# Four residual layers: convolutional attention, channel attention, selective scan, depthwise convolution

A Trainium2 kernel in raw Bass, and a series of changes to it. Each change is traced through the code, then its result is given.

The kernel normalises the image and runs four layers over channel-packed SBUF buffers taken from one arena tensor, with tensor writing all matmul results into the eight PSUM banks of `ps`. Layer 0 walks 16 strips of eight rows: tensor builds base features, vector and tensor do the depthwise taps, and scalar moves results out of PSUM for a Gram matrix that gpsimd sums into `gacc`. Layer 2 runs a 16-state scan in four chunks of 1024 columns per channel tile: tensor broadcasts B and C rows, scalar computes the exponentials, vector scans, and tensor sums the states in `py`. Each engine has its own instruction stream, and hand-written semaphores order the work between engines inside a block. Several counters receive starting increments, so that the first trips of a loop pass waits on buffers that are still free.

## The inputs

The reference program's inputs, by name, type and shape:

~~~text
x: float32 [2, 192, 64, 64]
L0_conv_w_qkv: float32 [576, 192]
L0_conv_w_dw3: float32 [576, 1, 3, 3]
L0_conv_w_dw5: float32 [576, 1, 5, 5]
L0_conv_w_dw7: float32 [576, 1, 7, 7]
L0_conv_w_pconv: float32 [576, 1728]
L0_conv_w_proj: float32 [192, 192]
L0_conv_temperature: float32 [8, 1, 1]
L0_conv_attn_scales: float32 [3]
L1_conv_w_qkv: float32 [576, 192]
L2_conv_W_proj: float32 [416, 192]
L2_conv_b_proj: float32 [416]
L2_conv_A_log: float32 [192, 16]
L2_conv_D: float32 [192]
L2_conv_dt_bias: float32 [192]
L2_conv_W_out: float32 [192, 192]
L2_conv_b_out: float32 [192]
L3_conv_w: float32 [192, 1, 7, 7]
L3_conv_b: float32 [192]
~~~

## The kernel

This version passes the check below. Parts that the changes do not touch are left out, as marked.

~~~python
import concourse.bass as bass
from concourse import mybir
from contextlib import ExitStack
F32 = mybir.dt.float32
BF16 = mybir.dt.bfloat16
ALU = mybir.AluOpType
ACT = mybir.ActivationFunctionType
AX = mybir.AxisListType.X
B, C, H, W = 2, 192, 64, 64
HW = H * W
HC = C // 2
QKV = 3 * C
HEADS, HD = 8, 24
HH = HC // HD
EPS_GN = 1e-5
BH = 2 * B
NT = 3
NTT, NG, CG = 3, 3, 64
R = 8
NS = H // R
RB = R + 6
PW_ = W + 6
PX = R * W
KS = [3, 5, 7]
TAPS = [k * k for k in KS]
NTAP = sum(TAPS)
SLOTS = 28
TSL = 6
KT = 15
KG75, KG3 = 9, 12
OPS = NTT * NTAP + NG * TSL
N_STATE = 16
CH = 1024
ROWS_V = 40
def depthwise_plan():
    def chain(src, ktile, taps):
        return [(src, ktile, n == 0, dy, dx, w) for n, (dy, dx, w) in enumerate(taps)]
    def tile(t):
        cs, w0 = [], 0
# ... lines 40 to 53 left out
PLAN = depthwise_plan()
LAST = {}
PREV = []
for _n, _o in enumerate(PLAN):
    PREV.append(LAST.get(_o[1], 0))
    LAST[_o[1]] = _n + 1
SRC_LAST = {}
for _n, _o in enumerate(PLAN):
    SRC_LAST[_o[0]] = _n + 1
class Arena:
# ... lines 64 to 93 left out
def linear(nc, out, wa, wc, o0, t, src, n0, n):
    last = None
    if t < 2:
        lo = 64 * t
        nc.tensor.matmul(out, wa[:, o0:o0 + 128], src[:, t, n0:n0 + n], start=True, stop=False)
        return nc.tensor.matmul(out, wc[lo:lo + 64, o0:o0 + 128], src[lo:lo + 64, 2, n0:n0 + n], start=False, stop=True)
    for b in range(B):
        lo = 64 * b
        nc.tensor.matmul(out[lo:lo + 64], wa[:, o0 + 128:o0 + 192], src[:, b, n0:n0 + n], start=True, stop=False)
        last = nc.tensor.matmul(out[lo:lo + 64], wc[lo:lo + 64, o0 + 128:o0 + 192], src[lo:lo + 64, 2, n0:n0 + n],
                                start=False, stop=True)
    return last
def build(nc, inp, out):
    with ExitStack() as ctx:
        SIZE = 53100
        mem = ctx.enter_context(nc.sbuf_tensor("mem", [128, SIZE], F32))
        ps = ctx.enter_context(nc.psum_tensor("ps", [128, 8, 512], F32))
        n_sem = [0]
        def sem(name):
            n_sem[0] += 1
            return ctx.enter_context(nc.semaphore(f"{name}_{n_sem[0]}"))
        def dram(name, shape):
            return nc.dram_tensor(name, shape, F32).ap()
# ... lines 117 to 136 left out
def group_norm(nc, sem, ar, ps, inp, x_dram, layer, ident, xnp=None, xt=None, padded=None):
# ... lines 138 to 169 left out
    with nc.Block() as block:
        @block.sync
        def _(sp):
            for t in range(NT):
                for p0, b, c0, n in pieces(t):
                    sp.dma_start(xt[p0:p0 + n, t, :], x_dram[b, c0:c0 + n, :]).then_inc(loaded[t], 16)
            if layer == 0:
                sp.dma_start(ident, inp["ident"]).then_inc(consts, 16)
            sp.dma_start(gm, inp["gmat"]).then_inc(consts, 16)
            if xnp is not None:
# ... lines 180 to 185 left out
                for t in range(NT):
                    sp.wait_ge(normed[t], 1)
                    for p0, b, c0, n in pieces(t):
                        sp.dma_start(xnp[b, c0:c0 + n, 3:H + 3, :].rearrange("c r w -> c (r w)"),
                                     xt[p0:p0 + n, t, :]).then_inc(stored, 16)
                        n_st += 1
# ... lines 192 to 232 left out
        def _(pe):
            pe.wait_ge(consts, 32 if layer == 0 else 16)
            pe.wait_ge(stat_done, 1)
            for t in range(NT):
                last = linear(nc, ps[:, t, 0:2], gm[:, 0:192], gm[:, 192:384], 0, t, mv, 0, 2)
            last.then_inc(averaged, 1)
        @block.scalar
        def _(act):
            act.wait_ge(ready, 1)
            nc.scalar.activation(sd, var, ACT.Sqrt).then_inc(rooted, 1)
            act.wait_ge(chain, NT * 8 + NT + 1 + 4 + 7)
            nc.scalar.activation(dest(2), source(2), ACT.Identity, bias=nb[:, 2:3],
                                 scale=rs[:, 2:3]).then_inc(normed[2], 1)
def layer0_conv(nc, sem, ar, ps, inp, xnp, ident, gacc, attn_w, xin, x1):
# ... lines 247 to 271 left out
    xs_loaded = sem("l0_strip_loaded")
    xs_used = sem("l0_strip_used")
    base_sum = sem("l0_base_in_psum")
    base_out = sem("l0_base_in_sbuf")
# ... lines 276 to 278 left out
    acc_done = sem("l0_pconv_done")
    qkv_out = sem("l0_qkv_in_sbuf")
    gram_sum = sem("l0_gram_in_psum")
    gram_out = sem("l0_gram_in_sbuf")
    gram_add = sem("l0_gram_added")
    ORDER = {("T", 0): 0, ("G", 0): 1, ("T", 1): 2, ("G", 1): 3, ("G", 2): 4, ("T", 2): 5}
    def buf(kind, n):
        return (baseT if kind == "T" else baseG)[:, n, :].rearrange("p (r w) -> p r w", r=RB)
    with nc.Block() as block:
        @block.sync
        def _(sp):
            for dst, name in ((wbase[0:HC], "wbase"), (wt, "wt"), (wg3, "wg3"), (wd, "wd"), (mask2, "mask2"), (pw, "pw")):
                sp.dma_start(dst, inp[name]).then_inc(weights, 16)
            for b in range(B):
                with sp.Fori(0, NS) as s:
                    i = s + NS * b
                    sp.wait_ge(xs_used, i)
                    sp.dma_start(xs[0:HC], xnp[b, :, bass.ds(s * R, RB), :].rearrange("(h p) r w -> p h (r w)", h=2)
                                 ).then_inc(xs_loaded, 16)
        @block.gpsimd
        def _(pool):
            nc.gpsimd.memset(baseT, 0.0).then_inc(cleared, 1)
            nc.gpsimd.memset(baseG, 0.0).then_inc(cleared, 1)
            nc.gpsimd.memset(gacc, 0.0).then_inc(gcleared, 1)
            pool.wait_ge(weights, 96)
            for g in range(NG):
                nc.gpsimd.tensor_tensor(
                    diag[:, g * SLOTS:(g + 1) * SLOTS, :].rearrange("p s (u c) -> p (s u) c", u=2),
                    mask2.unsqueeze(1).to_broadcast([128, 2 * SLOTS, CG]),
                    wd[:, g * SLOTS:(g + 1) * SLOTS, :].rearrange("p s u -> p (s u)").unsqueeze(2).to_broadcast([128, 2 * SLOTS, CG]),
                    ALU.mult).then_inc(diag_ready, 1)
            pool.wait_ge(gcleared, 1)
            for b in range(B):
                with pool.Fori(0, NS) as s:
                    i = s + NS * b
                    pool.wait_ge(gram_out, i + 1)
                    nc.gpsimd.tensor_tensor(gacc[0:HC, 2 * b:2 * b + 2, :], gacc[0:HC, 2 * b:2 * b + 2, :],
                                            gtmp[0:HC], ALU.add).then_inc(gram_add, 1)
                    pool.wait_ge(gram_add, i + 1)
        @block.vector
        def _(dve):
            dve.sem_inc(dw_ops, OPS)
            dve.wait_ge(weights, 96)
            def strip(i):
                for n, (src, ktile, first, r0, c0, w) in enumerate(PLAN):
                    if src[1] == 0 and src[0] == "T" and n == 0 or n and PLAN[n - 1][0] != src:
                        dve.wait_ge(base_out, 6 * i + ORDER[src] + 1)
                    x = buf(*src)[:, r0:r0 + R, c0:c0 + W]
                    o = slot(ktile).rearrange("p (r w) -> p r w", r=R)
                    if first:
                        ins = nc.vector.tensor_scalar(o, x, (wt if src[0] == "T" else wg3)[:, w:w + 1], None, ALU.mult)
                    else:
                        dve.wait_ge(dw_ops, OPS * (i + 1) + PREV[n])
                        ins = nc.vector.scalar_tensor_tensor(out=o, in0=x, scalar=(wt if src[0] == "T" else wg3)[:, w:w + 1],
                                                             in1=o, op0=ALU.mult, op1=ALU.add)
                    ins.then_inc(dw_ops, 1)
            with dve.Fori(0, B * NS) as s:
                strip(s)
        @block.scalar
        def _(act):
            act.wait_ge(cleared, 2)
            def base_copy(i, kind, n):
                act.wait_ge(base_sum, 6 * i + ORDER[kind, n] + 1)
                act.wait_ge(dw_ops, OPS * i + SRC_LAST[kind, n])
                src = psb[:, :, 0:RB // 2 * W].rearrange("p a (r w) -> p a r w", w=W)
                if kind == "T":
                    dst = buf(kind, n)[:, :, 3:3 + W].rearrange("p (a r) w -> p a r w", a=2)
                    nc.scalar.copy(dst, src).then_inc(base_out, 1)
                else:
                    d0 = buf(kind, n)[0:CG, :, 3:3 + W].rearrange("p (a r) w -> p a r w", a=2)
                    d1 = buf(kind, n)[CG:128, :, 2:2 + W].rearrange("p (a r) w -> p a r w", a=2)
                    nc.scalar.copy(d0, src[0:CG])
                    nc.scalar.copy(d1, src[CG:128]).then_inc(base_out, 1)
            def group_copy(i3, g):
                act.wait_ge(gdw_sum, i3)
                nc.scalar.copy(slot(KG75 + g), psd).then_inc(gdw_out, 1)
            def body(b, s, last):
# ... lines 356 to 360 left out
                base_copy(i, "T", 2)
                group_copy(3 * i + 3, 2)
                if not last:
                    base_copy(i + 1, "T", 0)
                    base_copy(i + 1, "G", 0)
                    group_copy(3 * i + 4, 0)
                act.wait_ge(acc_done, i + 1)
                nc.scalar.copy(qk, psa[:, :, 0:2 * C])
                k0 = 4 * s + 4 * NS * b
                nc.scalar.copy(vt[:, bass.ds(k0, 4), 0:128], psa[:, :, 2 * C:512])
                nc.scalar.copy(vt[:, bass.ds(k0, 4), 128:192], psv).then_inc(qkv_out, 1)
                act.wait_ge(gram_sum, i + 1)
                act.wait_ge(gram_add, i)
                nc.scalar.copy(gtmp[0:HC, :, 0:2 * HC], psb[0:HC, 0, 0:4 * HC].rearrange("p (a c) -> p a c", a=2))
                nc.scalar.copy(gtmp[0:HC, :, 2 * HC:3 * HC], psb[0:HC, 1, 0:2 * HC].rearrange("p (a c) -> p a c", a=2)
                               ).then_inc(gram_out, 1)
            base_copy(0, "T", 0)
            base_copy(0, "G", 0)
            group_copy(1, 0)
            with act.Fori(0, NS) as s:
                body(0, s, False)
            with act.Fori(0, NS - 1) as s:
                body(1, s, False)
            body(1, NS - 1, True)
        @block.tensor
        def _(pe):
            def base(i, kind, n):
                m = 6 * i + ORDER[kind, n]
                pe.wait_ge(base_out, m)
                if (kind, n) == ("T", 1):
                    pe.wait_ge(gram_out, i)
                if (kind, n) == ("T", 0):
                    pe.wait_ge(xs_loaded, 16 * (i + 1))
                o0 = (n if kind == "T" else NTT + n) * 128
                for h in range(2):
                    for a in range(2):
                        ins = nc.tensor.matmul(psb[:, a, 0:RB // 2 * W], wbase[0:HC, h, o0:o0 + 128],
                                               xs[0:HC, h, a * RB // 2 * W:(a + 1) * RB // 2 * W],
                                               start=(h == 0), stop=(h == 1))
                ins.then_inc(base_sum, 1)
            def group_depthwise(i, g, m):
                pe.wait_ge(base_out, 6 * i + ORDER["G", g] + 1)
                pe.wait_ge(gdw_out, m)
# ... lines 404 to 408 left out
            def pconv(k, first=False, last=False):
                d = slot(k)
                for p in range(4):
                    nc.tensor.matmul(psa[:, p, :], d[:, 128 * p:128 * p + 128], pw[:, k, 0:512], start=first, stop=last)
                    ins = nc.tensor.matmul(psv[:, p, :], d[:, 128 * p:128 * p + 128], pw[:, k, 512:QKV],
                                           start=first and p == 0, stop=last, skip_group_check=True)
                return ins
            def tiles(i, ks):
                for k in ks:
                    pe.wait_ge(dw_ops, OPS * (i + 1) + LAST[k])
                    ins = pconv(k, last=(k == 8))
                return ins
            def gram(i):
                pe.wait_ge(qkv_out, i + 1)
                for p in range(4):
                    for h in range(2):
                        sel = qk[:, p, :].rearrange("p (a c) -> p a c", a=2)[:, :, h * HC:(h + 1) * HC]
                        nc.tensor.matmul(psb[0:HC, 0, 2 * HC * h:2 * HC * (h + 1)].rearrange("p (a c) -> p a c", a=2),
                                         qk[:, p, h * HC:(h + 1) * HC], sel,
                                         start=(p == 0 and h == 0), stop=(p == 3), skip_group_check=True)
                        ks = qk[:, p, C + h * HC:C + (h + 1) * HC]
                        ins = nc.tensor.matmul(psb[0:HC, 1, HC * h:HC * (h + 1)], ks, ks,
                                               start=(p == 0 and h == 0), stop=(p == 3), skip_group_check=True)
                ins.then_inc(gram_sum, 1)
            def body(i, last):
                pe.wait_ge(gdw_out, 3 * i + 1)
                pe.wait_ge(qkv_out, i)
                pconv(KG75, first=True)
                base(i, "T", 1)
                base(i, "G", 1)
                base(i, "G", 2)
                group_depthwise(i, 1, 3 * i + 1)
                base_t2 = base(i, "T", 2)
                pe.wait_ge(base_out, 6 * i + 6)
                pe.sem_inc(xs_used, 1)
                pe.wait_ge(gdw_out, 3 * i + 2)
                pconv(KG75 + 1)
                tiles(i, [0, 1, 2, KG3, KG3 + 1, KG3 + 2])
                group_depthwise(i, 2, 3 * i + 2)
                if not last:
                    base(i + 1, "T", 0)
                    base(i + 1, "G", 0)
                pe.wait_ge(gdw_out, 3 * i + 3)
                pconv(KG75 + 2)
                tiles(i, [3, 4, 5])
                if not last:
                    group_depthwise(i + 1, 0, 3 * i + 3)
                tiles(i, [6, 7, 8]).then_inc(acc_done, 1)
                gram(i)
            pe.wait_ge(weights, 96)
            base(0, "T", 0)
            base(0, "G", 0)
            pe.wait_ge(diag_ready, NG)
            group_depthwise(0, 0, 0)
            with pe.Fori(0, NS) as s:
                body(s, False)
            with pe.Fori(0, NS - 1) as s:
                body(s + NS, False)
            body(2 * NS - 1, True)
    ar.at = loop_at
    attention(nc, sem, ar, ps, inp, ident, gacc, attn_w, 0)
    m0 = ar.take(BH, C)
# ... lines 471 to 482 left out
    with nc.Block() as block:
# ... lines 484 to 489 left out
        def _(sp):
            sp.dma_start(wp[0:HC], inp["wproj0"]).then_inc(wp_loaded, 16)
            for i in range(B * NS):
                j = i % 2
                if i >= 2:
                    sp.wait_ge(o_st, 16 * (i - 1))
                b, s = i // NS, i % NS
                sp.dma_start(xr[0:HC, 2 * j:2 * j + 2, :],
                             xin[b, :, s * PX:(s + 1) * PX].rearrange("(h p) n -> p h n", h=2)).then_inc(x_loaded[j], 16)
                if i >= 1:
                    store(sp, i - 1)
            store(sp, B * NS - 1)
            sp.wait_ge(o_st, 16 * B * NS)
        @block.tensor
        def _(pe):
            pe.wait_ge(wp_loaded, 16)
            for bh in range(BH):
                ins = nc.tensor.matmul(ps[0:HC, bh, 0:C], attn_w[0:HC, bh, :], wp[0:HC, bh % 2, :], start=True, stop=True)
            ins.then_inc(m_sum, 1)
            pe.wait_ge(m_out, 1)
# ... lines 510 to 530 left out
        def _(act):
            act.wait_ge(m_sum, 1)
            nc.scalar.copy(m0[0:HC], ps[0:HC, 0:BH, 0:C]).then_inc(m_out, 1)
            for i in range(B * NS):
                act.wait_ge(v_sum, i + 1)
                if i >= 2:
                    act.wait_ge(o_sum, i - 1)
                nc.scalar.copy(vs[0:HC, 2 * (i % 2):2 * (i % 2) + 2, :], ps[0:HC, 2 * (i % 2):2 * (i % 2) + 2, :]
                               ).then_inc(v_out, 1)
        @block.vector
        def _(dve):
            for i in range(B * NS):
                j = i % 2
                dve.wait_ge(o_sum, i + 1)
                dve.wait_ge(x_loaded[j], 16 * (i // 2 + 1))
                nc.vector.tensor_tensor(xr[0:HC, 2 * j:2 * j + 2, :], ps[0:HC, 4 + 2 * j:6 + 2 * j, :],
                                        xr[0:HC, 2 * j:2 * j + 2, :], ALU.add).then_inc(o_add, 1)
def attention(nc, sem, ar, ps, inp, ident, gacc, attn_w, layer):
# ... lines 549 to 554 left out
    sc = ar.take(BH, HC)
    bm = ar.take(HH)
    a = ar.take(BH, HD)
    e = ar.take(BH, HD)
# ... lines 559 to 578 left out
    P_ = slice(0, HC)
    def bc(v, shape):
        return v.to_broadcast(shape)
    with nc.Block() as block:
        @block.sync
        def _(sp):
            sp.dma_start(bm[P_], inp["head_mask"]).then_inc(consts, 16)
            sp.dma_start(temp[P_], inp["temperature_rows"]).then_inc(consts, 16)
            sp.dma_start(scl[P_], inp["scales_rows"]).then_inc(consts, 16)
            sp.dma_start(tri[P_], inp["tri"]).then_inc(consts, 16)
        @block.tensor
        def _(pe):
            pe.wait_ge(diag_k, 1)
            nc.tensor.matmul(ps[P_, 0, 0:BH * HC], ones[P_, :], dg[P_].rearrange("p a c -> p (a c)"),
                             start=True, stop=True).then_inc(bcast, 1)
        @block.scalar
        def _(act):
            act.wait_ge(sums, 1)
            nc.scalar.activation(nrm[P_], ssq[P_], ACT.Sqrt).then_inc(roots, 1)
            act.wait_ge(centred, 1)
            nc.scalar.activation(e[P_], em[P_], ACT.Exp).then_inc(exped, 1)
        @block.vector
        def _(dve):
# ... lines 602 to 606 left out
            V = nc.vector
# ... lines 608 to 620 left out
            step(V.tensor_tensor(sc[P_].rearrange("p b (h j) -> p b h j", h=HH), sc[P_].rearrange("p b (h j) -> p b h j", h=HH),
                                 bc(bm[P_].unsqueeze(1).unsqueeze(3), [HC, BH, HH, HD]), ALU.mult))
            step(V.tensor_reduce(a[P_], sc[P_].rearrange("p b (h j) -> p b j h", h=HH), AX, ALU.add))
            step(V.tensor_tensor(a[P_], a[P_], bc(rcp[P_, 0, :].unsqueeze(2), [HC, BH, HD]), ALU.mult))
# ... lines 625 to 642 left out
            parts = [HD // 2, HD * 2 // 3, HD * 3 // 4] if layer == 0 else [HD]
            for k, top in enumerate(parts):
                if layer == 0:
                    step(V.tensor_scalar(em[P_], rank[P_], float(top), None, ALU.is_lt))
# ... lines 647 to 657 left out
            for b in range(BH):
                step(V.tensor_tensor(attn_w[P_, b, :].rearrange("p (h j) -> p h j", h=HH),
                                     bc(wsum[P_, b, :].unsqueeze(1), [HC, HH, HD]),
                                     bc(bm[P_].unsqueeze(2), [HC, HH, HD]), ALU.mult))
def residual_block(nc, sem, ps, tag, res_dram, out_dram, xr, linear_of, bias=None):
    NP = NT * 2
# ... lines 664 to 672 left out
    with nc.Block() as block:
        def store(sp, i):
            t, n0 = i // 2, (i % 2) * 2048
            sp.wait_ge(added, 4 * (i + 1))
            for p0, b, c0, n in pieces(t):
                sp.dma_start(out_dram[b, c0:c0 + n, n0:n0 + 2048], xr[p0:p0 + n, i % 2, :]).then_inc(stored, 16)
        @block.sync
        def _(sp):
            for i in range(NP):
                t, n0 = i // 2, (i % 2) * 2048
                if i >= 2:
                    sp.wait_ge(stored, 16 * after[i - 2])
                for p0, b, c0, n in pieces(t):
                    sp.dma_start(xr[p0:p0 + n, i % 2, :], res_dram[b, c0:c0 + n, n0:n0 + 2048]).then_inc(loaded[i % 2], 16)
                if i >= 1:
                    store(sp, i - 1)
            store(sp, NP - 1)
            sp.wait_ge(stored, 16 * after[-1])
        @block.tensor
        def _(pe):
            for m in range(NP * 4):
                if m >= 8:
                    pe.wait_ge(added, m - 7)
                linear_of(ps[:, m % 8, :], m // 8, (m % 8) * 512).then_inc(summed, 1)
        @block.vector
        def _(dve):
            need = [0, 0]
            for m in range(NP * 4):
                i = m // 4
                if m % 4 == 0:
                    need[i % 2] += 16 * len(pieces(i // 2))
                    dve.wait_ge(loaded[i % 2], need[i % 2])
                dve.wait_ge(summed, m + 1)
                x = xr[:, i % 2, (m % 4) * 512:(m % 4) * 512 + 512]
                if bias is None:
                    ins = nc.vector.tensor_tensor(x, ps[:, m % 8, :], x, ALU.add)
                else:
                    ins = nc.vector.scalar_tensor_tensor(out=x, in0=ps[:, m % 8, :], scalar=bias[:, m // 8:m // 8 + 1],
                                                         in1=x, op0=ALU.add, op1=ALU.add)
                ins.then_inc(added, 1)
def layer1(nc, sem, ar, ps, inp, x1, x2, ident, gacc, attn_w):
# ... lines 714 to 717 left out
    SRC = [0, 2, 1]
    NB = HW // 128
# ... lines 720 to 736 left out
    with nc.Block() as block:
        @block.sync
        def _(sp):
            sp.dma_start(wqk[:, 0, :], inp["w1qk"][0:128, :]).then_inc(wload, 16)
            sp.dma_start(wqk[0:64, 1, :], inp["w1qk"][128:192, :]).then_inc(wload, 16)
            sp.dma_start(wv[0:HC], inp["w1v"]).then_inc(wload, 16)
        @block.tensor
        def _(pe):
            for k in range(NB + 1):
# ... lines 746 to 751 left out
                if k >= 1:
                    j = k - 1
                    pe.wait_ge(tout, j + 1)
                    for b in range(B):
                        for rb, x0, _, n in parts(b):
                            ins = nc.tensor.matmul(ps[0:n, 2 + rb, C * b:C * b + C], xt[:, j % 2, x0:x0 + n],
                                                   xt[:, j % 2, C * b:C * b + C],
                                                   start=(j == 0 and b == 0), stop=(j == NB - 1), skip_group_check=True)
                    if j == NB - 1:
                        ins.then_inc(xxsum, 1)
            pe.wait_ge(wload, 48)
            pe.wait_ge(xxout, 2)
            for b in range(B):
                for rb, _, c0, n in parts(b):
                    for kb in range(2):
                        kn = 64 if kb else 128
                        ins = nc.tensor.matmul(ps[0:n, 4 + 2 * b + rb, 0:2 * C], xx[0:kn, 2 * b + kb, c0:c0 + n],
                                               wqk[0:kn, kb, :], start=(kb == 0), stop=(kb == 1))
            ins.then_inc(tts, 1)
            pe.wait_ge(tto, 1)
            for b in range(B):
                for h in range(2):
                    for kb in range(2):
                        kn = 64 if kb else 128
                        t = tt[0:kn, 2 * b + kb, :]
                        nc.tensor.matmul(ps[0:HC, 2 * b + h, 0:2 * HC].rearrange("p (a c) -> p a c", a=2),
                                         wqk[0:kn, kb, h * HC:(h + 1) * HC],
                                         t.rearrange("p (a c) -> p a c", a=2)[:, :, h * HC:(h + 1) * HC],
                                         start=(kb == 0), stop=(kb == 1), skip_group_check=True)
                    for kb in range(2):
                        kn = 64 if kb else 128
                        ins = nc.tensor.matmul(ps[0:HC, 4 + 2 * b + h, 0:HC], wqk[0:kn, kb, C + h * HC:C + (h + 1) * HC],
                                               tt[0:kn, 2 * b + kb, C + h * HC:C + (h + 1) * HC],
                                               start=(kb == 0), stop=(kb == 1), skip_group_check=True)
            ins.then_inc(gsum, 1)
        @block.scalar
        def _(act):
            for k in range(NB):
                act.wait_ge(tsum, k + 1)
                nc.scalar.copy(xt[:, k % 2, :], ps[:, k % 2, 0:2 * C]).then_inc(tout, 1)
            act.wait_ge(xxsum, 1)
            nc.scalar.copy(xx.rearrange("p (b r) c -> p b r c", b=B)[:, :, 0, :],
                           ps[:, 2, 0:2 * C].rearrange("p (b c) -> p b c", b=B)).then_inc(xxout, 1)
            nc.scalar.copy(xx.rearrange("p (b r) c -> p b r c", b=B)[0:64, :, 1, :],
                           ps[0:64, 3, 0:2 * C].rearrange("p (b c) -> p b c", b=B)).then_inc(xxout, 1)
            act.wait_ge(tts, 1)
            nc.scalar.copy(tt.rearrange("p (b r) c -> p b r c", b=B)[:, :, 0, :],
                           ps[:, 4:8, 0:2 * C].rearrange("p (b r) c -> p b r c", b=B)[:, :, 0, :])
            nc.scalar.copy(tt.rearrange("p (b r) c -> p b r c", b=B)[0:64, :, 1, :],
                           ps[0:64, 4:8, 0:2 * C].rearrange("p (b r) c -> p b r c", b=B)[:, :, 1, :]).then_inc(tto, 1)
            act.wait_ge(gsum, 1)
            nc.scalar.copy(gacc[0:HC, :, 0:2 * HC], ps[0:HC, 0:4, 0:2 * HC])
            nc.scalar.copy(gacc[0:HC, :, 2 * HC:3 * HC], ps[0:HC, 4:8, 0:HC])
# ... lines 805 to 817 left out
    with nc.Block() as block:
        @block.tensor
        def _(pe):
            for bh in range(BH):
                ins = nc.tensor.transpose(ps[0:HC, 0, bh * HC:(bh + 1) * HC], attn_w[0:HC, bh, :], ident[0:HC, 0:HC])
            ins.then_inc(a_sum, 1)
            pe.wait_ge(a_out, 1)
            for b in range(B):
                for h in range(2):
                    nc.tensor.matmul(ps[:, 1 + b, h * HC:(h + 1) * HC], wv[0:HC, h, 0:128], awt[0:HC, 2 * b + h, :],
                                     start=(h == 0), stop=True, skip_group_check=True)
                    ins = nc.tensor.matmul(ps[64 * b:64 * b + 64, 3 + b, h * HC:(h + 1) * HC], wv[0:HC, h, 128:192],
                                           awt[0:HC, 2 * b + h, :], start=(h == 0), stop=True, skip_group_check=True)
            ins.then_inc(m_sum, 1)
        @block.scalar
        def _(act):
            act.wait_ge(a_sum, 1)
            nc.scalar.copy(awt[0:HC], ps[0:HC, 0, 0:BH * HC].rearrange("p (a c) -> p a c", a=BH)).then_inc(a_out, 1)
            act.wait_ge(m_sum, 1)
            nc.scalar.copy(ma, ps[:, 1:3, 0:C])
            for b in range(B):
                nc.scalar.copy(mc[64 * b:64 * b + 64], ps[64 * b:64 * b + 64, 3 + b, 0:C]).then_inc(m_out, 1)
    def lin(out, t, n0):
        if t < 2:
            lo = 64 * t
            nc.tensor.matmul(out, ma[:, t, 0:128], xn[:, t, n0:n0 + 512], start=True, stop=False)
            return nc.tensor.matmul(out, mc[lo:lo + 64, 0:128], xn[lo:lo + 64, 2, n0:n0 + 512], start=False, stop=True)
        for b in range(B):
            lo = 64 * b
            nc.tensor.matmul(out[lo:lo + 64], ma[:, b, 128:192], xn[:, b, n0:n0 + 512], start=True, stop=False)
            ins = nc.tensor.matmul(out[lo:lo + 64], mc[lo:lo + 64, 128:192], xn[lo:lo + 64, 2, n0:n0 + 512],
                                   start=False, stop=True)
        return ins
    xr = ar.take(2, 2048)
    residual_block(nc, sem, ps, "l1", x1, x2, xr, lin)
def layer2(nc, sem, ar, ps, inp, x2, x3, ident):
# ... lines 854 to 863 left out
    cols = ar.take(16)
    na = ar.take(NT, N_STATE)
    sel32 = ar.take(NT * N_STATE * 128 // 2)
    sel = sel32.bitcast(BF16).rearrange("p (a c) -> p a c", a=NT * N_STATE)
    bc3 = ar.take_bf16(2, HW)
    hs = ar.take(N_STATE)
    z = ar.take(HW)
    dx = ar.take(HW)
# ... lines 872 to 885 left out
    scratch.at = ring_at - 2 * HW
    stage = scratch.take(NT * N_STATE * 128)
    with nc.Block() as block:
        @block.sync
        def _(sp):
            for dst, name in ((wa, "w2a"), (wc, "w2c"), (woa, "wo2a"), (woc, "wo2c"), (cols[:, 0:15], "cols2"),
                              (na, "alog2"), (stage[0:96], "sel2"), (bias_s[0:64, 0:1], "bcbias2")):
                sp.dma_start(dst, inp[name]).then_inc(loaded, 16)
            sp.wait_ge(bcv, 5 * 8)
            for part in range(3):
                for x in range(2):
                    sp.dma_start(bc3[32 * part:32 * part + 32, x, :], parts[32 * x:32 * x + 32, part, :]).then_inc(moved, 16)
            sp.wait_ge(moved, 96)
        @block.tensor
        def _(pe):
            pe.wait_ge(loaded, 128)
            for k in range(8):
                if k >= 2:
                    pe.wait_ge(bch, k - 1)
                for x in range(2):
                    o0 = 2 * C + 64 * x
                    for b in range(B):
                        nc.tensor.matmul(ps[32 * x:32 * x + 32, k % 2, :], wa[:, o0 + 32 * b:o0 + 32 * b + 32],
                                         xn[:, b, 512 * k:512 * k + 512], start=(b == 0), stop=False)
                    ins = nc.tensor.matmul(ps[32 * x:32 * x + 32, k % 2, :], wc[:, o0:o0 + 32],
                                           xn[:, 2, 512 * k:512 * k + 512], start=False, stop=True)
                ins.then_inc(bcs, 1)
        @block.scalar
        def _(act):
            act.wait_ge(loaded, 128)
            nc.scalar.activation(na, na, ACT.Exp).then_inc(prep, 1)
            nc.scalar.copy(sel32.bitcast(BF16)[0:96], stage[0:96]).then_inc(selc, 1)
        @block.vector
        def _(dve):
            V = nc.vector
# ... lines 921 to 955 left out
def layer2_tile(nc, sems, ps, t, xn, y, wa, wc, cols, na, sel, bc3, hs, z, dx, da, dbx, hh, hc, ident):
    NC = HW // 512
    psum_in, x_out, d_out, vch, ach = sems[0:5]
    bsum, csum, exp_done, dbx_done, scan_done, hc_done, ysum, carried, yadd = sems[5:]
    m0, j0 = N_STATE * (HW // CH) * t, (HW // CH) * t
    lg = [(da.rearrange("p a b -> p (a b)"), 0), (dbx.rearrange("p a b -> p (a b)"), 2 * CH)]
    with nc.Block() as block:
        @block.tensor
        def _(pe):
            for k in range(NC):
                for x in range(2):
                    if k >= 4:
                        pe.wait_ge(x_out if x == 0 else d_out, NC * t + k - 3)
                    linear(nc, ps[:, 2 * (k % 4) + x, :], wa, wc, C * x, t, xn, 512 * k, 512).then_inc(psum_in, 1)
        @block.scalar
        def _(act):
            for k in range(NC):
                s = slice(512 * k, 512 * k + 512)
                act.wait_ge(psum_in, 2 * NC * t + 2 * k + 2)
                nc.scalar.activation(z[:, s], ps[:, 2 * (k % 4) + 1, :], ACT.Identity, bias=cols[:, 5 * t + 1:5 * t + 2]
                                     ).then_inc(d_out, 1)
            act.wait_ge(d_out, NC * (t + 1))
            n = 6 * t
            for func, kw in ((ACT.Abs, {}), (ACT.Exp, dict(scale=-1.0)), (ACT.Ln, dict(bias=1.0))):
                for buf, c0 in lg:
                    src = z[:, c0:c0 + 2 * CH] if func == ACT.Abs else buf
                    if func != ACT.Abs:
                        act.wait_ge(ach, n - 1)
                    nc.scalar.activation(buf, src, func, **kw).then_inc(ach, 1)
                    n += 1
        @block.vector
        def _(dve):
            V = nc.vector
# ... lines 989 to 992 left out
            n = 6 * t
            for i, (buf, c0) in enumerate(lg):
                s = slice(c0, c0 + 2 * CH)
                dve.wait_ge(ach, 6 * t + 5 + i)
                V.scalar_tensor_tensor(out=z[:, s], in0=z[:, s], scalar=0.0, in1=buf, op0=ALU.max, op1=ALU.add).then_inc(vch, 1)
# ... lines 998 to 1006 left out
    N = N_STATE
# ... lines 1008 to 1012 left out
    with nc.Block() as block:
        @block.tensor
        def _(pe):
            def b_bcast(j, n):
                m = m0 + N * j + n
                pe.wait_ge(dbx_done, m + 1)
                for a in range(2):
                    ins = nc.tensor.matmul(pb[n % 2][:, a, :], sel[0:96, N * t + n, :], bc3[0:96, 0, bass.ds(j * CH + 512 * a, 512)],
                                           start=True, stop=True)
                ins.then_inc(bsum, 1)
            def c_bcast(j, n):
                pe.wait_ge(hc_done, m0 + N * j + n + 2)
                for a in range(2):
                    ins = nc.tensor.matmul(pc[:, a, :], sel[0:96, N * t + n, :], bc3[0:96, 1, bass.ds(j * CH + 512 * a, 512)],
                                           start=True, stop=True)
                ins.then_inc(csum, 1)
            def accumulate(j, n):
                pe.wait_ge(hc_done, m0 + N * j + n + 3)
                if n == 0:
                    pe.wait_ge(yadd, j0 + j)
                for a in range(2):
                    ins = nc.tensor.matmul(py[:, a, :], ident, hc[:, n % 2, 512 * a:512 * a + 512], start=(n == 0), stop=(n == N - 1))
                ins.then_inc(ysum, 1)
            with pe.Fori(0, HW // CH) as j:
                b_bcast(j, 0)
                for n in range(N):
                    if n + 1 < N:
                        b_bcast(j, n + 1)
                    c_bcast(j, n)
                    accumulate(j, n)
        @block.scalar
        def _(act):
            with act.Fori(0, HW // CH) as j:
                for n in range(N):
                    m = m0 + N * j + n
                    act.wait_ge(scan_done, m + 1)
                    act.nop(nofuse=True)
                    nc.scalar.activation(da[:, n % 2, :], z[:, bass.ds(j * CH, CH)], ACT.Exp, scale=na[:, t, n:n + 1]
                                         ).then_inc(exp_done, 1)
                    if n >= 1:
                        act.wait_ge(scan_done, m + 2)
                        nc.scalar.copy(hs[:, n - 1:n], hh[:, (n - 1) % 2, CH - 1:CH]).then_inc(carried, 1)
                act.wait_ge(scan_done, m0 + N * j + N + 2)
                nc.scalar.copy(hs[:, N - 1:N], hh[:, (N - 1) % 2, CH - 1:CH]).then_inc(carried, 1)
        @block.vector
        def _(dve):
            V = nc.vector
            if t == 0:
                for s in (dbx_done, scan_done, hc_done, carried, ysum):
                    dve.sem_inc(s, 2)
            def product(j, n):
                m = m0 + N * j + n
                dve.wait_ge(bsum, m + 1)
                dve.wait_ge(scan_done, m + 1)
                V.tensor_tensor(halves(dbx[:, n % 2, :]), pb[n % 2], halves(dx[:, bass.ds(j * CH, CH)]), ALU.mult).then_inc(dbx_done, 1)
            def scan(j, n):
                m = m0 + N * j + n
                dve.wait_ge(dbx_done, m + 3)
                dve.wait_ge(exp_done, m + 1)
                dve.wait_ge(hc_done, m + 1)
                dve.wait_ge(carried, m + 1)
                V.tensor_tensor_scan(hh[:, n % 2, :], da[:, n % 2, :], dbx[:, n % 2, :], hs[:, n:n + 1],
                                     ALU.mult, ALU.add).then_inc(scan_done, 1)
# ... lines 1076 to 1081 left out
            with dve.Fori(0, HW // CH) as j:
# ... lines 1083 to 1088 left out
                dve.wait_ge(ysum, m0 + N * j + N + 2)
                V.tensor_tensor(halves(y[:, t, bass.ds(j * CH, CH)]), py, halves(y[:, t, bass.ds(j * CH, CH)]), ALU.add).then_inc(yadd, 1)
def layer3(nc, sem, ar, ps, inp, x3, xout, ident):
    xt = ar.take(NT, HW)
# ... lines 1093 to 1107 left out
    VP = ROWS_V * W
    NCH = (H - ROWS_V) // R
    def img(t):
        return pad[:, t * 4900:(t + 1) * 4900].rearrange("p (r w) -> p r w", r=70)
    with nc.Block() as block:
        @block.sync
        def _(sp):
            sp.dma_start(wts, inp["w3"]).then_inc(loaded, 16)
            sp.dma_start(bias, inp["b3"]).then_inc(loaded, 16)
            n = 0
            for t in range(NT):
                sp.wait_ge(added, NCH * (t + 1))
                for p0, b, c0, m in pieces(t):
                    sp.dma_start(xout[b, c0:c0 + m, VP:HW], xt[p0:p0 + m, t, VP:HW]).then_inc(stored, 16)
                    n += 1
            sp.wait_ge(taps, NT * 49)
            for t in range(NT):
                for p0, b, c0, m in pieces(t):
                    sp.dma_start(xout[b, c0:c0 + m, 0:VP], xt[p0:p0 + m, t, 0:VP]).then_inc(stored, 16)
                    n += 1
            sp.wait_ge(stored, 16 * n)
        @block.gpsimd
        def _(pool):
            pool.wait_ge(loaded, 32)
            for t in range(NT):
                if t >= 2:
                    pool.wait_ge(psum_done, NCH * (t - 1))
                nc.gpsimd.tensor_tensor(diag[:, 49 * (t % 2):49 * (t % 2) + 49, :],
                                        ident.unsqueeze(1).to_broadcast([128, 49, 128]),
                                        wts[:, t, :].unsqueeze(2).to_broadcast([128, 49, 128]), ALU.mult).then_inc(diag_ready, 1)
        @block.scalar
        def _(act):
            act.wait_ge(loaded, 32)
            for t in range(NT):
                nc.scalar.activation(xt[:, t, :], xt[:, t, :], ACT.Identity, bias=bias[:, t:t + 1]).then_inc(biased, 1)
        @block.tensor
        def _(pe):
            pe.wait_ge(chain, 12 * NT)
            for m in range(NT * NCH):
                t, k = m // NCH, m % NCH
                pe.wait_ge(diag_ready, t + 1)
                if m >= 8:
                    pe.wait_ge(added, m - 7)
                r0 = ROWS_V + R * k
                for a in range(49):
                    ins = nc.tensor.matmul(ps[:, m % 8, :].rearrange("p (r w) -> p r w", r=R), diag[:, 49 * (t % 2) + a, :],
                                           img(t)[:, r0 + a // 7:r0 + a // 7 + R, a % 7:a % 7 + W], start=(a == 0), stop=(a == 48))
                ins.then_inc(psum_done, 1)
        @block.vector
        def _(dve):
            V = nc.vector
# ... lines 1159 to 1190 left out
def layouts(v):
# ... lines 1192 to 1194 left out
    def packed_rows(w):
        return w[0:128], np.concatenate([w[128:192], w[128:192]], 0)
# ... lines 1197 to 1236 left out
    o["head_mask"] = np.kron(np.eye(HH), np.ones((HD, 1))).astype(f)
    o["temperature_rows"] = np.repeat(v["L0_conv_temperature"].reshape(2, HH), HD, 1).T
    o["scales_rows"] = np.broadcast_to(v["L0_conv_attn_scales"], (HC, 3))
    o["tri"] = np.broadcast_to(np.tril(np.ones((HD, HD), f), -1), (HC, HD, HD))
    w1 = v["L1_conv_w_qkv"]
    o["w1qk"] = w1[0:2 * C].T
    o["w1v"] = w1[2 * C:].reshape(2, HC, C).transpose(1, 0, 2)
    w2 = v["L2_conv_W_proj"].T
    z = np.zeros((C, N_STATE), f)
    bm, cm = w2[:, 2 * C:2 * C + N_STATE], w2[:, 2 * C + N_STATE:]
    w2p = np.concatenate([w2[:, 0:2 * C], bm, z, z, bm, cm, z, z, cm], 1)
    o["w2a"], o["w2c"] = packed_rows(w2p)
    for n, m in enumerate((bm, cm)):
        c0 = 2 * C + 64 * n
        o["w2c"][:, c0:c0 + 64] = 0
        o["w2c"][0:64, c0:c0 + N_STATE] = m[128:192]
        o["w2c"][64:128, c0 + N_STATE:c0 + 2 * N_STATE] = m[128:192]
    o["wo2a"], o["wo2c"] = packed_rows(v["L2_conv_W_out"].T)
    bp = v["L2_conv_b_proj"]
    five = np.stack([bp[0:C], bp[C:2 * C], v["L2_conv_dt_bias"], v["L2_conv_D"], v["L2_conv_b_out"]], 1)
    o["cols2"] = packed_vec(five).reshape(128, 15)
    bb, cb = bp[2 * C:2 * C + N_STATE], bp[2 * C + N_STATE:]
    o["bcbias2"] = np.concatenate([bb, bb, cb, cb]).reshape(64, 1)
    o["alog2"] = packed_vec(v["L2_conv_A_log"])
    sel = np.zeros((3, 32, NT, N_STATE, 128), f)
    for n in range(N_STATE):
        sel[:, n, 0, n, :] = 1
        sel[:, 16 + n, 1, n, :] = 1
        sel[:, n, 2, n, 0:64] = 1
        sel[:, 16 + n, 2, n, 64:128] = 1
    o["sel2"] = sel.reshape(96, NT * N_STATE * 128)
    o["w3"] = packed_vec(v["L3_conv_w"].reshape(C, 49))
    o["b3"] = packed_vec(v["L3_conv_b"])
    return o
def kernel(**inputs):
# ... lines 1272 to 1276 left out
    for name, a in layouts({k: np.asarray(a) for k, a in inputs.items()}).items():
        a = np.ascontiguousarray(a)
        arrays[f"in_{name}"] = a
        aps[name] = nc.dram_tensor(f"in_{name}", a.shape, mybir.dt.from_np(a.dtype), kind="ExternalInput").ap()
    res = nc.dram_tensor("out_0", (B, C, H, W), F32, kind="ExternalOutput").ap()
# ... lines 1282 to 1285 left out
~~~

## The check

Each version is built for the chip and then run in the instruction-level simulator with its race detector on. The run must end, and the outputs must be finite and agree with the reference within bounds. A version can fail by a data race (a PSUM bank conflict among them), a semaphore race, a deadlock, NaN or inf, wrong values, a read of memory that it has not written, or a refusal by the build. The simulator fills memory that was never written with NaN and refuses most reads of bytes that still belong to an earlier tile.

## Change 1, to the kernel above

~~~diff
--- before.py
+++ after.py
@@ -1046,7 +1046,7 @@
                 for n in range(N):
                     m = m0 + N * j + n
                     act.wait_ge(scan_done, m + 1)
-                    act.nop(nofuse=True)
+                    act.nop()
                     nc.scalar.activation(da[:, n % 2, :], z[:, bass.ds(j * CH, CH)], ACT.Exp, scale=na[:, t, n:n + 1]
                                          ).then_inc(exp_done, 1)
                     if n >= 1:
@@ -1246,11 +1246,6 @@
     bm, cm = w2[:, 2 * C:2 * C + N_STATE], w2[:, 2 * C + N_STATE:]
     w2p = np.concatenate([w2[:, 0:2 * C], bm, z, z, bm, cm, z, z, cm], 1)
     o["w2a"], o["w2c"] = packed_rows(w2p)
-    for n, m in enumerate((bm, cm)):
-        c0 = 2 * C + 64 * n
-        o["w2c"][:, c0:c0 + 64] = 0
-        o["w2c"][0:64, c0:c0 + N_STATE] = m[128:192]
-        o["w2c"][64:128, c0 + N_STATE:c0 + 2 * N_STATE] = m[128:192]
     o["wo2a"], o["wo2c"] = packed_rows(v["L2_conv_W_out"].T)
     bp = v["L2_conv_b_proj"]
     five = np.stack([bp[0:C], bp[C:2 * C], v["L2_conv_dt_bias"], v["L2_conv_D"], v["L2_conv_b_out"]], 1)
~~~

The change drops `nofuse=True` from scalar's `nop` before the `Exp` that writes `da`, and removes the loop in `layouts` that rewrites the B and C columns of `w2c`. Two things are to be checked: whether that `Exp` still starts only after `scan_done` reaches `m + 1`, and whether `wc[:, o0:o0 + 32]` keeps the two batches held in `xn[:, 2, ...]` in separate output rows.

Scalar's `Exp` for state m writes `da[:, n % 2, :]`, which `scan` last read for state m - 2. Vector starts `scan_done` at 2 with `dve.sem_inc(s, 2)`, so `act.wait_ge(scan_done, m + 1)` stands for m - 1 finished scans, states 0 to m - 2. That line remains ahead of the `Exp`, and the `nop` names no buffer and no count, so the slot is free.

`w2p` places `bm, z, z, bm, cm, z, z, cm` from column 2 * C = 384, each 16 wide. `packed_rows` stacks rows 128 to 191 twice, so without the loop `wc[:, 384:416]` holds `bm, z` in both halves. `xn[:, 2, ...]` carries batch 0 in partitions 0 to 63 and batch 1 in 64 to 127, as `lo = 64 * b` in `linear` shows.

The matmul contracts all 128 partitions. Output rows 0 to 15, batch 0's B, therefore collect both batches' upper channels, while rows 16 to 31, batch 1's, collect zeros. With `x = 1` the same happens to C at columns 448 to 479. Both batches are scanned with mixed or incomplete B and C.

Verdict: it gives wrong values.

Result: the version gave wrong values.

~~~text
output 0 (2, 192, 64, 64): relative error 7.187e-02 (under 2e-2 is asked for); farthest at (1, 83, 50, 10): 4.717887878417969 for 1.1262435913085938
~~~

## Change 2, to the kernel above

~~~diff
--- before.py
+++ after.py
@@ -292,7 +292,7 @@
             for b in range(B):
                 with sp.Fori(0, NS) as s:
                     i = s + NS * b
-                    sp.wait_ge(xs_used, i)
+                    sp.wait_ge(xs_used, i + 1)
                     sp.dma_start(xs[0:HC], xnp[b, :, bass.ds(s * R, RB), :].rearrange("(h p) r w -> p h (r w)", h=2)
                                  ).then_inc(xs_loaded, 16)
         @block.gpsimd
@@ -308,13 +308,14 @@
                     wd[:, g * SLOTS:(g + 1) * SLOTS, :].rearrange("p s u -> p (s u)").unsqueeze(2).to_broadcast([128, 2 * SLOTS, CG]),
                     ALU.mult).then_inc(diag_ready, 1)
             pool.wait_ge(gcleared, 1)
+            pool.sem_inc(gram_add, 1)
             for b in range(B):
                 with pool.Fori(0, NS) as s:
                     i = s + NS * b
-                    pool.wait_ge(gram_out, i + 1)
+                    pool.wait_ge(gram_out, i + 2)
                     nc.gpsimd.tensor_tensor(gacc[0:HC, 2 * b:2 * b + 2, :], gacc[0:HC, 2 * b:2 * b + 2, :],
                                             gtmp[0:HC], ALU.add).then_inc(gram_add, 1)
-                    pool.wait_ge(gram_add, i + 1)
+                    pool.wait_ge(gram_add, i + 2)
         @block.vector
         def _(dve):
             dve.sem_inc(dw_ops, OPS)
@@ -337,6 +338,8 @@
         @block.scalar
         def _(act):
             act.wait_ge(cleared, 2)
+            act.sem_inc(gram_out, 1)
+            act.sem_inc(qkv_out, 1)
             def base_copy(i, kind, n):
                 act.wait_ge(base_sum, 6 * i + ORDER[kind, n] + 1)
                 act.wait_ge(dw_ops, OPS * i + SRC_LAST[kind, n])
@@ -370,7 +373,7 @@
                 nc.scalar.copy(vt[:, bass.ds(k0, 4), 0:128], psa[:, :, 2 * C:512])
                 nc.scalar.copy(vt[:, bass.ds(k0, 4), 128:192], psv).then_inc(qkv_out, 1)
                 act.wait_ge(gram_sum, i + 1)
-                act.wait_ge(gram_add, i)
+                act.wait_ge(gram_add, i + 1)
                 nc.scalar.copy(gtmp[0:HC, :, 0:2 * HC], psb[0:HC, 0, 0:4 * HC].rearrange("p (a c) -> p a c", a=2))
                 nc.scalar.copy(gtmp[0:HC, :, 2 * HC:3 * HC], psb[0:HC, 1, 0:2 * HC].rearrange("p (a c) -> p a c", a=2)
                                ).then_inc(gram_out, 1)
@@ -388,7 +391,7 @@
                 m = 6 * i + ORDER[kind, n]
                 pe.wait_ge(base_out, m)
                 if (kind, n) == ("T", 1):
-                    pe.wait_ge(gram_out, i)
+                    pe.wait_ge(gram_out, i + 1)
                 if (kind, n) == ("T", 0):
                     pe.wait_ge(xs_loaded, 16 * (i + 1))
                 o0 = (n if kind == "T" else NTT + n) * 128
@@ -419,7 +422,7 @@
                     ins = pconv(k, last=(k == 8))
                 return ins
             def gram(i):
-                pe.wait_ge(qkv_out, i + 1)
+                pe.wait_ge(qkv_out, i + 2)
                 for p in range(4):
                     for h in range(2):
                         sel = qk[:, p, :].rearrange("p (a c) -> p a c", a=2)[:, :, h * HC:(h + 1) * HC]
@@ -432,7 +435,7 @@
                 ins.then_inc(gram_sum, 1)
             def body(i, last):
                 pe.wait_ge(gdw_out, 3 * i + 1)
-                pe.wait_ge(qkv_out, i)
+                pe.wait_ge(qkv_out, i + 1)
                 pconv(KG75, first=True)
                 base(i, "T", 1)
                 base(i, "G", 1)
@@ -455,6 +458,7 @@
                     group_depthwise(i + 1, 0, 3 * i + 3)
                 tiles(i, [6, 7, 8]).then_inc(acc_done, 1)
                 gram(i)
+            pe.sem_inc(xs_used, 1)
             pe.wait_ge(weights, 96)
             base(0, "T", 0)
             base(0, "G", 0)
@@ -1029,7 +1033,7 @@
             def accumulate(j, n):
                 pe.wait_ge(hc_done, m0 + N * j + n + 3)
                 if n == 0:
-                    pe.wait_ge(yadd, j0 + j)
+                    pe.wait_ge(yadd, j0 + j + 1)
                 for a in range(2):
                     ins = nc.tensor.matmul(py[:, a, :], ident, hc[:, n % 2, 512 * a:512 * a + 512], start=(n == 0), stop=(n == N - 1))
                 ins.then_inc(ysum, 1)
@@ -1039,7 +1043,9 @@
                     if n + 1 < N:
                         b_bcast(j, n + 1)
                     c_bcast(j, n)
-                    accumulate(j, n)
+                    if n:
+                        accumulate(j, n - 1)
+                accumulate(j, N - 1)
         @block.scalar
         def _(act):
             with act.Fori(0, HW // CH) as j:
@@ -1060,6 +1066,7 @@
             if t == 0:
                 for s in (dbx_done, scan_done, hc_done, carried, ysum):
                     dve.sem_inc(s, 2)
+                dve.sem_inc(yadd, 1)
             def product(j, n):
                 m = m0 + N * j + n
                 dve.wait_ge(bsum, m + 1)
~~~

The change gives `xs_used`, `gram_add`, `gram_out`, `qkv_out` and `yadd` an initial increment, raises waits on them by one, and issues `accumulate(j, n - 1)` after `c_bcast(j, n)`. Two things are to be checked: whether every wait on these semaphores stands for the same completed work as before, and whether `hc[:, n % 2, :]` holds its product until the later `accumulate` has read it.

All five counters now start at 1. Sync waits for `xs_used` at i + 1, gpsimd for `gram_out` and `gram_add` at i + 2, scalar for `gram_add` at i + 1. Tensor waits for `gram_out` at i + 1, `qkv_out` at i + 1 and i + 2, `yadd` at j0 + j + 1. Less the 1, each asks for the old number of strips, copies or adds. Tensor's seed of `xs_used` precedes its wait on `weights`, and scalar's pair needs only two memsets, so no seed depends on work it releases.

`accumulate(j, n - 1)` waits for `hc_done` at m0 + N * j + n + 2, the very count that `c_bcast(j, n)` just awaited, so the move adds no wait. The product that next rewrites that slot of `hc` is state n + 1's, and it needs the C row that `c_bcast(j, n + 1)` puts in `pc`.

That call is queued behind `accumulate(j, n - 1)`. The Trainium skill's page "PSUM — Partial Sum Buffer" states that matmuls start and complete in program order, so the old product has been read when the new row arrives.

Verdict: it passes the check.

Result: the version passed the check.

## Change 3, on top of change 2

~~~diff
--- before.py
+++ after.py
@@ -1033,7 +1033,7 @@
             def accumulate(j, n):
                 pe.wait_ge(hc_done, m0 + N * j + n + 3)
                 if n == 0:
-                    pe.wait_ge(yadd, j0 + j + 1)
+                    pe.wait_ge(yadd, j0 + j)
                 for a in range(2):
                     ins = nc.tensor.matmul(py[:, a, :], ident, hc[:, n % 2, 512 * a:512 * a + 512], start=(n == 0), stop=(n == N - 1))
                 ins.then_inc(ysum, 1)
~~~

The change lowers the `yadd` threshold in `accumulate` from `j0 + j + 1` to `j0 + j`, leaving vector's initial increment of `yadd` in place. Two things are to be checked: whether `accumulate(j, 0)` writes `py` only after the previous chunk's add into `y` has read it, and whether the `hc_done` count which that call awaits is reached only after that add has finished.

Vector adds 1 to `yadd` at t = 0, and then 1 per chunk with the add of `py` into `y`. In `accumulate(j, 0)` the threshold j0 + j is therefore met after j0 + j - 1 adds, one short of the previous chunk's. By this wait alone, `start=(n == 0)` could overwrite `py` before that add had read it.

The same call first waits for `hc_done` at m0 + N * j + 3. That counter starts at 2, so the wait stands for m0 + N * j + 1 products, the last being state 0 of chunk j. Vector works on chunk j in trip j of its `Fori`, and each trip ends with `dve.wait_ge(ysum, m0 + N * j + N + 2)` and the add. Chunk j - 1's add thus precedes chunk j's products on vector's queue.

The Trainium skill's page "VectorE: DVE Perf Modes" has each Vector op followed by a pipeline flush after its last input. `scan(j, 0)` further awaits the completion of `product(j, 0)`, behind the add. Once `hc_done` shows chunk j's first product, `py` has been consumed, and its restart is safe.

Verdict: it passes the check.

Result: the version passed the check.
